# A change to a kernel

A Trainium2 kernel in Tile for eight cores. Each change is traced through the code before it is run; then its result is given, and at the end why.

## The inputs

From the reference program:

~~~python
kernel_name = 'mk_audio_tower_d1_tok_audfeat512_r4_81dd2d'
~~~

The reference program's inputs, by name, type and shape, before any split over the cores:

~~~text
x: bfloat16 [32, 125, 24]
L0_tok_W: bfloat16 [128, 120]
L0_tok_b: bfloat16 [128]
L0_tok_gamma: bfloat16 [128]
L0_tok_beta: bfloat16 [128]
L0_attn_Wq: bfloat16 [128, 128]
L0_attn_bq: bfloat16 [128]
L0_attn_Wk: bfloat16 [128, 128]
L0_attn_bk: bfloat16 [128]
L0_attn_Wv: bfloat16 [128, 128]
L0_attn_bv: bfloat16 [128]
L0_attn_Wo: bfloat16 [128, 128]
L0_attn_bo: bfloat16 [128]
L0_ffn_gate_w: bfloat16 [16, 128]
L0_ffn_re_w1: bfloat16 [16, 128, 512]
L0_ffn_re_b1: bfloat16 [16, 512]
L0_ffn_re_w2: bfloat16 [16, 512, 128]
L0_ffn_re_b2: bfloat16 [16, 128]
L0_ffn_se_w1: bfloat16 [2, 128, 512]
L0_ffn_se_b1: bfloat16 [2, 512]
L0_ffn_se_w2: bfloat16 [2, 512, 128]
L0_ffn_se_b2: bfloat16 [2, 128]
~~~

## The kernel

This version passes the check below.

~~~python
import contextlib
import ml_dtypes
import numpy as np
import concourse.bass as bass
import concourse.tile as tile
from concourse import mybir
BF = mybir.dt.bfloat16
F32 = mybir.dt.float32
ACTF = mybir.ActivationFunctionType
OP = mybir.AluOpType
AX = mybir.AxisListType
T, NB, NT, H, F, E, SH = 121, 4, 484, 128, 512, 16, 2
PN = 2 * T
NE = E + SH
ALL8 = [list(range(8))]
def input_shard_spec():
    return {"x": (("core_a", "core_b", "hbm"), None, None)}
def _consts():
    p = np.arange(128)
    ident = np.eye(128, dtype=np.float32)
    cols = np.zeros((128, 8), np.float32)
    cols[:, 0] = (p // 16) % 2 == 0
    cols[:, 1] = (p // 16) % 2 == 1
    cols[:, 2] = -(p % 32 == 16).astype(np.float32)
    cols[:, 3] = -(p % 32 == 0).astype(np.float32)
    cols[:, 4] = p == 127
    cols[:, 5] = -0.5 * (p != 127)
    a = np.concatenate([ident, cols], 1).astype(ml_dtypes.bfloat16)
    blk = (p[:, None] // 16 == p[None, :] // 16).astype(np.float32)
    cen = ident - 1.0 / 128
    cen0 = cen.copy()
    cen0[:, 127] = 0.0
    mean = np.full((128, 128), 1.0 / 128, np.float32)
    b = np.concatenate([blk, cen, cen0, mean], 1).astype(ml_dtypes.bfloat16)
    return a, b
def kernel(tc, ins, outs):
    nc = tc.nc
    V, S, G, PE = nc.vector, nc.scalar, nc.gpsimd, nc.tensor
    out = outs[0]
    ca_np, cb_np = _consts()
    ca_d = nc.inline_tensor(ca_np, name="ca_tab")
    cb_d = nc.inline_tensor(cb_np, name="cb_tab")
    ET = mybir.EngineType
    with contextlib.ExitStack() as st:
        st.enter_context(tc.manual_schedule(engines={ET.PE, ET.Activation, ET.DVE, ET.SP}))
        cp = st.enter_context(tc.sbuf_pool(name="const", bufs=1))
        wp = st.enter_context(tc.sbuf_pool(name="weights", bufs=1))
        fr = cp.tile([T, NB, 120], BF, name="fr")
        nc.sync.dma_start(out=fr[:], in_=bass.AP(ins["x"][:, :, :].tensor, 0, [[24, T], [3000, NB], [1, 120]]))
        ca = cp.tile([128, 136], BF, name="ca")
        nc.scalar.dma_start(out=ca[:], in_=ca_d[:, :])
        idb = ca[:, 0:128]
        wc = cp.tile([128, 120], BF, name="wc")
        nc.sync.dma_start(out=wc[:], in_=ins["L0_tok_W"][:, :])
        vecs = cp.tile([128, 8], BF, name="vecs")
        def ldvec(eng, i, k):
            eng.dma_start(out=vecs[:, i : i + 1], in_=ins[k][:].rearrange("(p o) -> p o", o=1))
        ldvec(nc.scalar, 0, "L0_tok_b")
        S.preload_act_table_set("natural_log_exp_and_others")
        for i, k in enumerate(("L0_tok_gamma", "L0_tok_beta", "L0_attn_bq", "L0_attn_bk", "L0_attn_bv", "L0_attn_bo")):
            ldvec(G, i + 1, k)
        cb = cp.tile([128, 512], BF, name="cb")
        nc.sync.dma_start(out=cb[:], in_=cb_d[:, :])
        blk, cen, cen0, onem = (cb[:, 128 * i : 128 * i + 128] for i in range(4))
        wa = cp.tile([128, 4, 128], BF, name="wa")
        for i, k in enumerate("qkvo"):
            nc.sync.dma_start(out=wa[:, i, :], in_=ins["L0_attn_W" + k][:, :])
        gw = cp.tile([16, 128], BF, name="gw")
        nc.sync.dma_start(out=gw[:], in_=ins["L0_ffn_gate_w"][:, :])
        w1 = wp.tile([128, NE, F], BF, name="w1")
        w1b = wp.tile([127, NE, F], BF, name="w1b")
        w1p = wp.tile([128, NE, F], BF, name="w1p")
        w2 = wp.tile([128, NE, 4, H], BF, name="w2")
        groups = [("se", 0, 2, 0), ("re", 0, 4, 2), ("re", 4, 8, 6), ("re", 8, 12, 10), ("re", 12, 16, 14)]
        b2 = cp.tile([128, 128], BF, name="b2")
        V.memset(b2[:], 0.0)
        def load_group(pre, lo, hi, s):
            n = hi - lo
            s1 = ins[f"L0_ffn_{pre}_w1"][lo:hi]
            nc.sync.dma_start(out=w1[:, s : s + n, :], in_=s1.rearrange("e p f -> p e f"))
            nc.sync.dma_start(
                out=w1b[:, s : s + n, :],
                in_=bass.AP(s1.tensor, lo * H * F + 127 * F, [[0, 127], [H * F, n], [1, F]]),
            )
            nc.sync.dma_start(out=w1p[127:128, s : s + n, :], in_=ins[f"L0_ffn_{pre}_b1"][lo:hi, :].rearrange("(o e) f -> o e f", o=1))
            nc.sync.dma_start(
                out=w2[:, s : s + n, :, :],
                in_=ins[f"L0_ffn_{pre}_w2"][lo:hi].rearrange("e (p c) h -> p e c h", c=4),
            )
        eps = cp.tile([128, 2], F32, name="eps")
        V.memset(eps[:, 0:1], 1e-5)
        V.memset(eps[:, 1:2], 1e-6)
        eps5, eps6 = eps[:, 0:1], eps[:, 1:2]
        zz = cp.tile([128, 128], BF, name="zz")
        V.memset(zz[:], 0.0)
        PT = cp.tile([128, NB, 8, 128], BF, name="PT")
        V.memset(PT[:, :, :, T:128], 0.0)
        NM = cp.tile([T, NB, 256], BF, name="NM")
        V.memset(NM[:], 0.0)
        vaug = cp.tile([T, NB, 8, 17], BF, name="vaug")
        V.memset(vaug[:], 1.0)
        W18 = cp.tile([T, 4, 128], BF, name="W18")
        V.memset(W18[:], 0.0)
        V.memset(W18[:, :, 16:18], 0.5)
        gbuf = [cp.tile([128, 4, 492], BF, name=f"gb{i}") for i in range(3)]
        for g in gbuf:
            V.memset(g[:, :, NT:492], 0.0)
        wTs = cp.tile([128, 4, 128], BF, name="wTs")
        V.memset(wTs[:], 0.0)
        res = cp.tile([128, 2, 2 * H], BF, name="res")
        V.memset(res[:], 0.0)
        p2 = st.enter_context(tc.psum_pool(name="psL2", bufs=2))
        pa = st.enter_context(tc.psum_pool(name="psA", bufs=1))
        pz = st.enter_context(tc.psum_pool(name="psZ", bufs=1))
        ps = contextlib.ExitStack()
        pb = ps.enter_context(tc.psum_pool(name="psB", bufs=2))
        pc = ps.enter_context(tc.psum_pool(name="psC", bufs=2))
        def mm(o, l, r, start=True, stop=True):
            PE.matmul(o, l, r, start=start, stop=stop)
        acc0 = pz.tile([128, 4, 128], F32, tag="z", name="acc0")
        def warm(n, w=512):
            for _ in range(n):
                mm(acc0[:].rearrange("p j h -> p (j h)")[:, 0:w], idb, cb[:, 0:w])
        hv = [slice(PN * i, PN * i + PN) for i in range(2)]
        h = cp.tile([128, NT], F32, name="h")
        st6 = cp.tile([128, 2, 6], F32, name="st6")
        fT = cp.tile([120, NB, T], BF, name="fT")
        wcT = cp.tile([120, 128], BF, name="wcT")
        vf = cp.tile([128, 8], F32, name="vf")
        cf = cp.tile([128, 8], F32, name="cf")
        idf = cp.tile([128, 128], F32, name="idf")
        me, mo, ce, co, e127, lsc = (cf[:, i : i + 1] for i in range(6))
        cg_, cbe_, bq_, bk_, _, bo_ = (vf[:, i : i + 1] for i in range(1, 7))
        fps = [pb.tile([128, 2, 128], BF, tag="s", name="fps") for q in range(2)]
        wps = pc.tile([128, 128], BF, tag="n", name="wps")
        for b in range(2):
            PE.transpose(fps[0][0:120, b, 0:T], fr[:, b, :], idb[0:T, 0:T])
        PE.transpose(wps[0:120, :], wc[:], idb)
        for b in range(2):
            PE.transpose(fps[1][0:120, b, 0:T], fr[:, 2 + b, :], idb[0:T, 0:T])
        V.tensor_copy(fT[:, 0:2, :], fps[0][0:120, :, 0:T])
        V.tensor_copy(wcT[:], wps[0:120, :])
        V.tensor_copy(fT[:, 2:4, :], fps[1][0:120, :, 0:T])
        V.tensor_copy(vf[:, 0:1], vecs[:, 0:1])
        V.tensor_copy(cf[:], ca[:, 128:136])
        V.tensor_copy(idf[:], idb)
        for q in range(2):
            hps = p2.tile([128, PN], F32, tag="l2", name="hps")
            mm(hps[:], wcT[:], fT[:, 2 * q : 2 * q + 2, :].rearrange("p b t -> p (b t)"))
            S.activation(h[:, hv[q]], hps[:], ACTF.Relu, bias=vf[:, 0:1])
            V.bn_stats(st6[:, q, :], h[:, hv[q]])
        V.tensor_copy(w1[0:1, 0, 0:1], st6[0:1, 1, 0:1])
        stall = cp.tile([128, 8, 12], F32, name="stall")
        with tc.collective(replica_groups=ALL8, shared_outs=[stall[:]], sems=1) as cc:
            (recv,) = cc.sems
            inc = cc.remote_dma_broadcast_einops(stall[:], st6[:].rearrange("p q s -> p (q s)"), remote_sem=recv, repeat="R p f -> S p R f")
            cc.wait_inc(recv, inc, acquire=[stall[:]])
        for g in groups:
            load_group(*g)
        nc.sync.dma_start(out=b2[0:16, :], in_=ins["L0_ffn_re_b2"][:, :])
        nc.sync.dma_start(out=b2[16:18, :], in_=ins["L0_ffn_se_b2"][:, :])
        wT = cp.tile([128, 4, 128], BF, name="wT")
        wTps = pc.tile([128, 4, 128], BF, tag="n", name="wTps")
        for i in range(4):
            PE.transpose(wTps[:, i, :], wa[:, i, :], idb)
        S.activation(wT[:], wTps[:], ACTF.Copy)
        warm(5)
        gwf = cp.tile([16, 128], F32, name="gwf")
        gm = cp.tile([16, 2], F32, name="gm")
        V.tensor_copy(vf[:, 1:7], vecs[:, 1:7])
        V.tensor_reduce(gm[:, 0:1], gw[:], AX.X, OP.add)
        V.tensor_scalar(gm[:, 1:2], gm[:, 0:1], 1.0 / 128, None, OP.mult)
        V.tensor_scalar(gwf[:], gw[:], gm[:, 1:2], None, OP.subtract)
        gps = pb.tile([128, 16], F32, tag="s", name="gps")
        PE.transpose(gps[:], gwf[:], idf[0:16, 0:16])
        bops = pb.tile([128, 2], F32, tag="s", name="bops")
        mm(bops[:, 0:1], wT[:, 3, :], vecs[:, 5:6])
        mm(bops[:, 1:2], cen, vecs[:, 2:3])
        warm(3)
        gwh = cp.tile([128, 16], BF, name="gwh")
        gwl = cp.tile([128, 16], BF, name="gwl")
        bop = cp.tile([128, 2], F32, name="bop")
        ceng = cp.tile([128, 128], BF, name="ceng")
        V.tensor_scalar(ceng[:], cen, cg_, None, OP.mult)
        mv = cp.tile([128, 2], F32, name="mv")
        V.bn_aggr(mv[:], stall[:].rearrange("p r s -> p (r s)"))
        AB = cp.tile([128, 8], F32, name="AB")
        S.activation(AB[:, 2:3], mv[:, 1:2], ACTF.Ln, bias=eps5)
        S.activation(AB[:, 3:4], AB[:, 2:3], ACTF.Exp, scale=-0.5)
        V.tensor_copy(bop[:, 1:2], bops[:, 1:2])
        yb = cp.tile([128, NT], BF, name="yb")
        aT = cp.tile([128, NT], BF, name="aT")
        for p in range(2):
            V.tensor_scalar(yb[:, hv[p]], h[:, hv[p]], mv[:, 0:1], AB[:, 3:4], OP.subtract, OP.mult)
        def norm(srcs, nm, row127, lhs, bias):
            ycs, sqs, y0s, vps, lvs, rss = [], [], [], [], [], []
            for i, src in enumerate(srcs):
                yc = pb.tile([128, PN], F32, tag="s", name="yc")
                mm(yc[:], lhs, src)
                ycs.append(yc)
            for i, src in enumerate(srcs):
                sq = cp.tile([128, PN], BF, name=f"sq{nm}{i}")
                S.activation(sq[:], ycs[i][:], ACTF.Square, **bias)
                sqs.append(sq)
                if row127:
                    y0 = pb.tile([128, PN], F32, tag="s", name="y0")
                    mm(y0[:], cen0, src)
                    y0s.append(y0)
                else:
                    y0s.append(ycs[i])
            warm(1, 256)
            for i in range(len(srcs)):
                vp = pc.tile([128, PN], F32, tag="n", name="vp")
                mm(vp[:], onem, sqs[i][:])
                lv = cp.tile([128, PN], F32, name=f"lv{nm}{i}")
                rs = cp.tile([128, PN], F32, name=f"rs{nm}{i}")
                S.activation(lv[:], vp[:], ACTF.Ln, bias=eps5)
                S.activation(rs[:], lv[:], ACTF.Exp, scale=lsc if row127 else -0.5)
                rss.append(rs)
            return y0s, rss
        y0s, rss = norm([yb[:, hv[p]] for p in range(2)], "a", False, ceng[:], dict(bias=bop[:, 1:2]))
        warm(4)
        V.tensor_copy(gwh[:], gps[:])
        V.tensor_tensor(gwl[:], gps[:], gwh[:], OP.subtract)
        V.tensor_tensor(bop[:, 0:1], bops[:, 0:1], bo_, OP.add)
        V.tensor_tensor(AB[:, 0:1], AB[:, 3:4], cg_, OP.mult)
        V.scalar_tensor_tensor(AB[:, 1:2], mv[:, 0:1], AB[:, 0:1], cbe_, OP.mult, OP.subtract)
        V.tensor_tensor(AB[:, 4:5], bop[:, 0:1], AB[:, 1:2], OP.subtract)
        for p in range(2):
            V.scalar_tensor_tensor(aT[:, hv[p]], y0s[p][:], bop[:, 1:2], rss[p][:], OP.add, OP.mult)
        yres = cp.tile([128, NT], F32, name="yres")
        kT = cp.tile([128, NT], BF, name="kT")
        qT = cp.tile([128, NT], BF, name="qT")
        ks = cp.tile([128, NT], F32, name="ks")
        kr = cp.tile([128, NT], BF, name="kr")
        qh = cp.tile([128, NT], BF, name="qh")
        km = [cp.tile([128, NT], BF, name=f"km{i}") for i in range(2)]
        qm = [cp.tile([128, NT], BF, name=f"qm{i}") for i in range(2)]
        qa = [cp.tile([128, NT], BF, name=f"qa{i}") for i in range(2)]
        otok = cp.tile([T, NB, 128], BF, name="otok")
        orec = cp.tile([T, NB, 8], F32, name="orec")
        oT = cp.tile([128, NT], BF, name="oT")
        h2 = cp.tile([128, NT], F32, name="h2")
        h2b = cp.tile([128, NT], BF, name="h2b")
        h2l = cp.tile([128, NT], BF, name="h2l")
        xT = cp.tile([128, NT], BF, name="xT")
        lgs = cp.tile([16, NT], F32, name="lgs")
        qps, ksps, vps = [], [], []
        for p in range(2):
            kps = p2.tile([128, PN], F32, tag="l2", name="kps")
            mm(kps[:], wT[:, 1, :], aT[:, hv[p]])
            V.tensor_scalar(kT[:, hv[p]], kps[:], bk_, 0.0, OP.add, OP.max)
            qps.append(pb.tile([128, PN], F32, tag="s", name="qps"))
            mm(qps[p][:], wT[:, 0, :], aT[:, hv[p]])
        for p in range(2):
            ksps = pc.tile([128, PN], F32, tag="n", name="ksps")
            mm(ksps[:], blk, kT[:, hv[p]])
            S.activation(qT[:, hv[p]], qps[p][:], ACTF.Relu, bias=bq_)
            S.activation(ks[:, hv[p]], ksps[:], ACTF.Ln, bias=eps6)
            S.activation(kr[:, hv[p]], ks[:, hv[p]], ACTF.Exp, scale=-1.0)
        for p in range(2):
            vps.append(p2.tile([128, 2, 128], F32, tag="l2", name="vps"))
            for b in range(2):
                mm(vps[p][0:T, b, :], aT[:, (2 * p + b) * T : (2 * p + b + 1) * T], wT[:, 2, :])
        warm(2)
        for p in range(2):
            S.activation(vaug[:, 2 * p : 2 * p + 2, :, 0:16], vps[p][0:T, :, :].rearrange("p b (h d) -> p b h d", d=16), ACTF.Copy)
        for i, (m, cc_) in enumerate(((me, ce), (mo, co))):
            V.tensor_scalar(km[i][:], kT[:], m, cc_, OP.mult, OP.add)
        for p in range(2):
            V.tensor_tensor(qh[:, hv[p]], qT[:, hv[p]], kr[:, hv[p]], OP.mult)
            for i, m in enumerate((me, mo)):
                V.tensor_scalar(qm[i][:, hv[p]], qh[:, hv[p]], m, None, OP.mult)
        S.activation(yres[:], h[:], ACTF.Identity, bias=AB[:, 4:5], scale=AB[:, 0:1])
        def scores(p, g):
            sp = (pc if g % 2 else pb).tile([128, 2, 2, 128], F32, tag="n" if g % 2 else "s", name="sp")
            r = slice(32 * g, 32 * g + 32)
            for par in range(2):
                for b in range(2):
                    c = slice((2 * p + b) * T, (2 * p + b + 1) * T)
                    PE.matmul(sp[0:T, b, par, 0:T], qm[par][r, c], kT[r, c], start=True, stop=True, tile_position=(32 * g, 0))
            V.tensor_reduce(NM[:, 2 * p : 2 * p + 2, 32 * g + 16 : 32 * g + 129 : 112], sp[0:T, :, :, 0:T], AX.X, OP.max)
        nmp = [None, None]
        def tmax(p):
            nmp[p] = nmps = pa.tile([128, 2, 2, 128], BF, tag="m", name="nmps")
            for par in range(2):
                for b in range(2):
                    PE.transpose(nmps[:, par, b, 0:T], NM[:, 2 * p + b, par * 128 : par * 128 + 128], idb[0:T, 0:T])
        def addmax(p):
            nmps = nmp[p]
            for par in range(2):
                V.tensor_tensor(
                    qa[par][:, hv[p]].rearrange("p (b t) -> p b t", b=2),
                    nmps[:, par, :, 0:T],
                    qm[par][:, hv[p]].rearrange("p (b t) -> p b t", b=2),
                    OP.add,
                )
        def probs(p, g):
            sp = p2.tile([128, 2, 2, 128], F32, tag="l2", name="sp2")
            r = slice(32 * g, 32 * g + 32)
            for par in range(2):
                for b in range(2):
                    c = slice((2 * p + b) * T, (2 * p + b + 1) * T)
                    PE.matmul(sp[0:T, b, par, 0:T], km[par][r, c], qa[par][r, c], start=True, stop=True, tile_position=(32 * g, 0))
            S.activation(PT[0:T, 2 * p : 2 * p + 2, 2 * g : 2 * g + 2, 0:T], sp[0:T, :, :, 0:T], ACTF.Exp)
        ops = [None, None]
        def pv(p, g):
            if g == 0:
                ops[p] = pc.tile([128, 2, 8, 17], F32, tag="n", name="ops")
            for hh in (2 * g, 2 * g + 1):
                for b in range(2):
                    mm(ops[p][:, b, hh, :], PT[0:T, 2 * p + b, hh, :], vaug[:, 2 * p + b, hh, :])
        def ao1(p):
            bs = slice(2 * p, 2 * p + 2)
            V.reciprocal(orec[:, bs, :], ops[p][0:T, :, :, 16])
            V.tensor_tensor(
                otok[:, bs, :].rearrange("p b (h d) -> p b h d", d=16),
                ops[p][0:T, :, :, 0:16],
                orec[:, bs, :].unsqueeze(3).to_broadcast([T, 2, 8, 16]),
                OP.mult,
            )
        def ao2(p):
            otps = pa.tile([128, 2, 128], BF, tag="m", name="otps")
            for b in range(2):
                PE.transpose(otps[:, b, 0:T], otok[:, 2 * p + b, :], idb[0:T, 0:T])
            V.tensor_copy(oT[:, hv[p]].rearrange("c (b t) -> c b t", b=2), otps[:, :, 0:T])
        wop = [None, None]
        def ao3(p):
            c = hv[p]
            wops = wop[p] = pc.tile([128, PN], F32, tag="n", name="wops")
            mm(wops[:], wT[:, 3, :], oT[:, c])
            V.tensor_tensor(h2b[:, c], wops[:], yres[:, c], OP.add)
        def h2f(p):
            V.tensor_tensor(h2[:, hv[p]], wop[p][:], yres[:, hv[p]], OP.add)
            V.tensor_tensor(h2l[:, hv[p]], h2[:, hv[p]], h2b[:, hv[p]], OP.subtract)
        def jv(t, p):
            return t[:, hv[p]].rearrange("c (q j) -> c j q", j=2)
        ln = [None, None]
        def ln2a(p, mid=None, pre=None):
            if pre:
                pre()
            yc = pb.tile([128, PN], F32, tag="s", name="yc")
            mm(yc[:], cen, h2b[:, hv[p]])
            sq = cp.tile([128, PN], BF, name=f"sqb{p}")
            S.activation(sq[:], yc[:], ACTF.Square)
            if mid:
                mid()
            vp = pc.tile([128, PN], F32, tag="n", name="vp")
            mm(vp[:], onem, sq[:])
            lv = cp.tile([128, PN], F32, name=f"lvb{p}")
            rs = cp.tile([128, PN], F32, name=f"rsb{p}")
            S.activation(lv[:], vp[:], ACTF.Ln, bias=eps5)
            S.activation(rs[:], lv[:], ACTF.Exp, scale=lsc)
            y0 = pb.tile([128, PN], F32, tag="s", name="y0")
            mm(y0[:], cen0, h2b[:, hv[p]])
            ln[p] = [y0, rs]
        def ln2b(p):
            y0, rs = ln[p]
            V.scalar_tensor_tensor(
                xT[:, hv[p]].rearrange("c (j q) -> c q j", j=2),
                y0[:].rearrange("c (q j) -> c q j", j=2),
                e127,
                rs[:].rearrange("c (q j) -> c q j", j=2),
                OP.add,
                OP.mult,
            )
        lgps = [None, None]
        def logits(p):
            lgps[p] = p2.tile([16, PN], F32, tag="l2", name="lgp")
            mm(lgps[p][:], gwh[:], h2b[:, hv[p]], True, False)
            mm(lgps[p][:], gwh[:], h2l[:, hv[p]], False, False)
            mm(lgps[p][:], gwl[:], h2b[:, hv[p]], False, True)
        def logits2(p):
            V.tensor_tensor(lgs[:, hv[p]], lgps[p][:], ln[p][1][0:16, :], OP.mult)
        for g in range(4):
            scores(0, g)
        scores(1, 0)
        tmax(0)
        addmax(0)
        for g in range(1, 4):
            scores(1, g)
            probs(0, g - 1)
        probs(0, 3)
        tmax(1)
        addmax(1)
        pv(0, 0)
        pv(0, 1)
        probs(1, 0)
        probs(1, 1)
        pv(0, 2)
        pv(0, 3)
        ao1(0)
        probs(1, 2)
        probs(1, 3)
        ao2(0)
        pv(1, 0)
        pv(1, 1)
        pv(1, 2)
        ao3(0)
        pv(1, 3)
        ln2a(0, lambda: ao2(1), lambda: ao1(1))
        ao3(1)
        warm(1)
        ln2b(0)
        h2f(0)
        ln2a(1, lambda: warm(1))
        h2f(1)
        mm(acc0[:].rearrange("p j h -> p (j h)"), zz[:], cb[:], True, False)
        def racc(p, j):
            for t in (h2b, h2l):
                mm(acc0[0:T, 2 * p + j, :], jv(t, p)[:, j, :], idb, False, False)
        for j in range(2):
            racc(0, j)
        logits(0)
        S.preload_act_table_set("gelu_and_others")
        ln2b(1)
        V.tensor_scalar(w2[:, 0:2, :, :], w2[:, 0:2, :, :], 0.5, None, OP.mult)
        for s in range(NE):
            G.tensor_tensor(w1p[0:127, s, :], w1[0:127, s, :], w1b[:, s, :], OP.subtract)
        ps.close()
        p1 = st.enter_context(tc.psum_pool(name="psL1", bufs=2))
        lg = cp.tile([T, 4, 16], F32, name="lg")
        t8 = cp.tile([T, 4, 8], F32, name="t8")
        z = cp.tile([T, 4, 16], F32, name="z")
        msk = cp.tile([T, 4, 16], F32, name="msk")
        th = cp.tile([T, 4, 16], F32, name="th")
        den = cp.tile([T, 4, 16], F32, name="den")
        ex = cp.tile([T, 4, 16], F32, name="ex")
        sm = cp.tile([T, 4], F32, name="sm")
        wg = cp.tile([T, 4, 16], F32, name="wg")
        def bc(ap):
            return ap.to_broadcast([T, 4, 16])
        def gate0():
            lps = pa.tile([128, 4, 16], F32, tag="m", name="lps")
            for p in range(2):
                for j in range(2):
                    PE.transpose(lps[0:T, 2 * p + j, :], jv(lgs, p)[:, j, :], idf[0:16, 0:16])
            V.tensor_copy(lg[:], lps[0:T, :, :])
            for j in range(4):
                V.max(t8[:, j, :], lg[:, j, :])
            V.tensor_tensor(z[:], lg[:], bc(t8[:, :, 0:1]), OP.subtract)
            V.tensor_tensor(msk[:], lg[:], bc(t8[:, :, 3:4]), OP.is_ge)
        def gate_exp():
            S.activation(th[:], z[:], ACTF.Tanh, scale=0.5)
        def gate_exp2():
            V.tensor_scalar(den[:], th[:], -1.0, 1.0, OP.mult, OP.add)
            V.reciprocal(den[:], den[:])
            V.scalar_tensor_tensor(ex[:], th[:], 1.0, den[:], OP.add, OP.mult)
        def gate1():
            gate_exp2()
            V.tensor_reduce(sm[:], ex[:], AX.X, OP.add)
            V.reciprocal(sm[:], sm[:])
            V.scalar_tensor_tensor(z[:], ex[:], -1.0, bc(sm[:].unsqueeze(2)), OP.add, OP.mult)
        def gate2():
            gate_exp2()
            V.tensor_tensor(ex[:], ex[:], msk[:], OP.mult)
            V.tensor_reduce(sm[:], ex[:], AX.X, OP.add)
            V.reciprocal(sm[:], sm[:])
            V.tensor_tensor(wg[:], ex[:], bc(sm[:].unsqueeze(2)), OP.mult)
            V.tensor_copy(W18[:, :, 0:16], wg[:])
        def gate3():
            w18ps = pa.tile([128, 4, 128], BF, tag="m", name="w18ps")
            for j in range(4):
                PE.transpose(w18ps[:, j, 0:T], W18[:, j, :], idb[0:T, 0:T])
            V.tensor_copy(wTs[:, :, 0:T], w18ps[:, :, 0:T])
        acc = cp.tile([T, 4, 128], F32, name="acc")
        allr = [cp.tile([128, 8, 2 * H], BF, name=f"allr{p}") for p in range(2)]
        ov = out[:, :, :].rearrange("a t h -> (a t h)").rearrange("(r q p f) -> q p r f", r=8, q=2, p=T)
        units = [(s, None) for s in range(NE - 2)] + [(s, p) for p in range(2) for s in (NE - 2, NE - 1)]
        def l1(u, mid=None):
            s, p = units[u]
            gb = gbuf[u % 3]
            w1v = w1p[:, s, :].rearrange("k (p c) -> k c p", c=4)
            if p is None:
                for hf in range(2):
                    lp = p1.tile([128, 2, 512], F32, tag="l1", name="lp")
                    for c2 in range(2):
                        mm(lp[:, c2, 0:NT], w1v[:, 2 * hf + c2, :], xT[:])
                    if mid and hf:
                        mid()
                    S.activation(gb[:, 2 * hf : 2 * hf + 2, 0:NT], lp[:, :, 0:NT], ACTF.Gelu)
            else:
                lp = p1.tile([128, 4, 256], F32, tag="l1", name="lp")
                for c in range(4):
                    mm(lp[:, c, 0:PN], w1v[:, c, :], xT[:, hv[p]])
                S.activation(gb[:, :, hv[p]], lp[:, :, 0:PN], ACTF.Gelu)
        def l2(u, o, js, first, last):
            s = units[u][0]
            gb = gbuf[u % 3]
            for j in js:
                for c in range(4):
                    mm(o[:, j, :], gb[:, c, j * T : j * T + 128], w2[:, s, c, :], first and c == 0, last and c == 3 and (first or j == 3))
        def finish(p):
            with tc.collective(replica_groups=ALL8, shared_outs=[allr[p][:]], sems=1) as cc:
                (recv,) = cc.sems
                inc = cc.remote_dma_broadcast_einops(allr[p][:], res[:, p, :], remote_sem=recv, repeat="R p f -> S p R f")
                cc.wait_inc(recv, inc, acquire=[allr[p][:]])
            if p == 0:
                nc.sync.dma_start(out=ov[p], in_=allr[p][0:T, :, :])
            else:
                nc.sync.dma_start(out=ov[p][:, 0:4, :], in_=allr[p][0:T, 0:4, :])
                nc.scalar.dma_start(out=ov[p][:, 4:8, :], in_=allr[p][0:T, 4:8, :])
        l1(0)
        logits(1)
        logits2(0)
        logits2(1)
        for j in range(2):
            racc(1, j)
        for u, (s, p) in enumerate(units):
            if u + 1 < len(units):
                l1(u + 1)
            if u == 1:
                gate_exp()
            if u == 0:
                gate0()
                gate_exp()
                gate1()
            if u < 2:
                l2(u, acc0, range(4), False, u == 1)
                if u == 1:
                    gate2()
                    V.tensor_copy(acc[:], acc0[0:T, :, :])
                continue
            js = range(4) if p is None else range(2 * p, 2 * p + 2)
            o = p2.tile([128, 4, 128], F32, tag="l2", name="o")
            l2(u, o, js, True, True)
            e = s - 2
            for j in js:
                dst = acc[:, j, :] if s < NE - 1 else res[0:T, j // 2, (j % 2) * H : (j % 2) * H + H]
                V.scalar_tensor_tensor(dst, o[0:T, j, :], wg[:, j, e : e + 1], acc[:, j, :], OP.mult, OP.add)
            if u == 4:
                gate3()
            if u == 5:
                ob = pa.tile([128, 4, 128], F32, tag="m", name="ob")
                for j in range(4):
                    mm(ob[:, j, :], wTs[:, j, :], b2[:], True, True)
                V.tensor_tensor(acc[:], ob[0:T, :, :], acc[:], OP.add)
            if s == NE - 1:
                finish(p)
~~~

## The check

Each version is built for the chip and then run in the instruction-level simulator with its race detector on. The run must end, and the outputs must be finite and agree with the reference within bounds. A version can fail by a data race, a semaphore race, a deadlock, NaN or inf, wrong values, a read of memory that it has not written, or a refusal by the build. The simulator fills memory that was never written with NaN and refuses most reads of bytes that still belong to an earlier tile. Tile gives a tile its slot at its first write; tiles of one tag take their slots in the order in which the code first writes them, while other ready work may be reordered; a deadlock over slots is found when the kernel is built.

## Change 1, to the kernel above

~~~diff
--- before.py
+++ after.py
@@ -90,6 +90,8 @@
         eps = cp.tile([128, 2], F32, name="eps")
         V.memset(eps[:, 0:1], 1e-5)
         V.memset(eps[:, 1:2], 1e-6)
+        nhalf = cp.tile([128, 1], F32, name="nhalf")
+        V.memset(nhalf[:], -0.5)
         eps5, eps6 = eps[:, 0:1], eps[:, 1:2]
         zz = cp.tile([128, 128], BF, name="zz")
         V.memset(zz[:], 0.0)
@@ -102,13 +104,16 @@
         W18 = cp.tile([T, 4, 128], BF, name="W18")
         V.memset(W18[:], 0.0)
         V.memset(W18[:, :, 16:18], 0.5)
-        gbuf = [cp.tile([128, 4, 492], BF, name=f"gb{i}") for i in range(3)]
+        gbuf = [cp.tile([128, 4, 256], BF, name=f"gb{i}") for i in range(3)]
         for g in gbuf:
-            V.memset(g[:, :, NT:492], 0.0)
+            V.memset(g[:, :, PN:256], 0.0)
+        rsb = cp.tile([T, 2, 128], F32, name="rsb")
+        V.memset(rsb[:], 1.0)
         wTs = cp.tile([128, 4, 128], BF, name="wTs")
         V.memset(wTs[:], 0.0)
-        res = cp.tile([128, 2, 2 * H], BF, name="res")
-        V.memset(res[:], 0.0)
+        res = [cp.tile([128, n, H], BF, name=f"res{i}") for i, n in enumerate((2, 1, 1))]
+        for r_ in res:
+            V.memset(r_[:], 0.0)
         p2 = st.enter_context(tc.psum_pool(name="psL2", bufs=2))
         pa = st.enter_context(tc.psum_pool(name="psA", bufs=1))
         pz = st.enter_context(tc.psum_pool(name="psZ", bufs=1))
@@ -306,7 +311,7 @@
         ops = [None, None]
         def pv(p, g):
             if g == 0:
-                ops[p] = pc.tile([128, 2, 8, 17], F32, tag="n", name="ops")
+                ops[p] = (pa if p else pc).tile([128, 2, 8, 17], F32, tag="m" if p else "n", name="ops")
             for hh in (2 * g, 2 * g + 1):
                 for b in range(2):
                     mm(ops[p][:, b, hh, :], PT[0:T, 2 * p + b, hh, :], vaug[:, 2 * p + b, hh, :])
@@ -327,7 +332,7 @@
         wop = [None, None]
         def ao3(p):
             c = hv[p]
-            wops = wop[p] = pc.tile([128, PN], F32, tag="n", name="wops")
+            wops = wop[p] = (pa if p else pc).tile([128, PN], F32, tag="m" if p else "n", name="wops")
             mm(wops[:], wT[:, 3, :], oT[:, c])
             V.tensor_tensor(h2b[:, c], wops[:], yres[:, c], OP.add)
         def h2f(p):
@@ -336,24 +341,6 @@
         def jv(t, p):
             return t[:, hv[p]].rearrange("c (q j) -> c j q", j=2)
         ln = [None, None]
-        def ln2a(p, mid=None, pre=None):
-            if pre:
-                pre()
-            yc = pb.tile([128, PN], F32, tag="s", name="yc")
-            mm(yc[:], cen, h2b[:, hv[p]])
-            sq = cp.tile([128, PN], BF, name=f"sqb{p}")
-            S.activation(sq[:], yc[:], ACTF.Square)
-            if mid:
-                mid()
-            vp = pc.tile([128, PN], F32, tag="n", name="vp")
-            mm(vp[:], onem, sq[:])
-            lv = cp.tile([128, PN], F32, name=f"lvb{p}")
-            rs = cp.tile([128, PN], F32, name=f"rsb{p}")
-            S.activation(lv[:], vp[:], ACTF.Ln, bias=eps5)
-            S.activation(rs[:], lv[:], ACTF.Exp, scale=lsc)
-            y0 = pb.tile([128, PN], F32, tag="s", name="y0")
-            mm(y0[:], cen0, h2b[:, hv[p]])
-            ln[p] = [y0, rs]
         def ln2b(p):
             y0, rs = ln[p]
             V.scalar_tensor_tensor(
@@ -366,12 +353,18 @@
             )
         lgps = [None, None]
         def logits(p):
-            lgps[p] = p2.tile([16, PN], F32, tag="l2", name="lgp")
+            lgps[p] = (pa if p else p2).tile([16, PN], F32, tag="m" if p else "l2", name="lgp")
             mm(lgps[p][:], gwh[:], h2b[:, hv[p]], True, False)
             mm(lgps[p][:], gwh[:], h2l[:, hv[p]], False, False)
             mm(lgps[p][:], gwl[:], h2b[:, hv[p]], False, True)
         def logits2(p):
             V.tensor_tensor(lgs[:, hv[p]], lgps[p][:], ln[p][1][0:16, :], OP.mult)
+        def zero():
+            mm(acc0[:].rearrange("p j h -> p (j h)"), zz[:], cb[:], True, False)
+        def racc(p):
+            for j in range(2):
+                for t in (h2b, h2l):
+                    mm(acc0[0:T, 2 * p + j, :], jv(t, p)[:, j, :], idb, False, False)
         for g in range(4):
             scores(0, g)
         scores(1, 0)
@@ -386,154 +379,202 @@
         pv(0, 0)
         pv(0, 1)
         probs(1, 0)
-        probs(1, 1)
         pv(0, 2)
         pv(0, 3)
         ao1(0)
+        probs(1, 1)
+        ao2(0)
         probs(1, 2)
+        ao3(0)
+        yc = pb.tile([128, PN], F32, tag="s", name="yc")
+        mm(yc[:], cen, h2b[:, hv[0]])
+        sq = cp.tile([128, PN], BF, name="sqb0")
+        S.activation(sq[:], yc[:], ACTF.Square)
         probs(1, 3)
-        ao2(0)
-        pv(1, 0)
-        pv(1, 1)
-        pv(1, 2)
-        ao3(0)
-        pv(1, 3)
-        ln2a(0, lambda: ao2(1), lambda: ao1(1))
-        ao3(1)
-        warm(1)
+        h2f(0)
+        y0 = pb.tile([128, PN], F32, tag="s", name="y0")
+        mm(y0[:], cen0, h2b[:, hv[0]])
+        vp = pc.tile([128, PN], F32, tag="n", name="vp")
+        mm(vp[:], onem, sq[:])
+        lv = cp.tile([128, PN], F32, name="lvb0")
+        rs0 = cp.tile([128, PN], F32, name="rsb0")
+        S.activation(lv[:], vp[:], ACTF.Ln, bias=eps5)
+        S.activation(rs0[:], lv[:], ACTF.Exp, scale=lsc)
+        ln[0] = [y0, rs0]
+        S.preload_act_table_set("gelu_and_others")
+        for g in range(4):
+            pv(1, g)
+        zero()
+        racc(0)
+        logits(0)
         ln2b(0)
-        h2f(0)
-        ln2a(1, lambda: warm(1))
-        h2f(1)
-        mm(acc0[:].rearrange("p j h -> p (j h)"), zz[:], cb[:], True, False)
-        def racc(p, j):
-            for t in (h2b, h2l):
-                mm(acc0[0:T, 2 * p + j, :], jv(t, p)[:, j, :], idb, False, False)
-        for j in range(2):
-            racc(0, j)
-        logits(0)
-        S.preload_act_table_set("gelu_and_others")
-        ln2b(1)
+        logits2(0)
         V.tensor_scalar(w2[:, 0:2, :, :], w2[:, 0:2, :, :], 0.5, None, OP.mult)
         for s in range(NE):
             G.tensor_tensor(w1p[0:127, s, :], w1[0:127, s, :], w1b[:, s, :], OP.subtract)
         ps.close()
         p1 = st.enter_context(tc.psum_pool(name="psL1", bufs=2))
-        lg = cp.tile([T, 4, 16], F32, name="lg")
-        t8 = cp.tile([T, 4, 8], F32, name="t8")
-        z = cp.tile([T, 4, 16], F32, name="z")
-        msk = cp.tile([T, 4, 16], F32, name="msk")
-        th = cp.tile([T, 4, 16], F32, name="th")
-        den = cp.tile([T, 4, 16], F32, name="den")
-        ex = cp.tile([T, 4, 16], F32, name="ex")
-        sm = cp.tile([T, 4], F32, name="sm")
         wg = cp.tile([T, 4, 16], F32, name="wg")
+        gt = [{n: cp.tile([T, 2, 16], F32, name=f"{n}{p}") for n in ("lg", "z", "msk", "th", "den", "ex")} for p in range(2)]
+        for p in range(2):
+            gt[p]["t8"] = cp.tile([T, 2, 8], F32, name=f"t8{p}")
+            gt[p]["sm"] = cp.tile([T, 2], F32, name=f"sm{p}")
         def bc(ap):
-            return ap.to_broadcast([T, 4, 16])
-        def gate0():
-            lps = pa.tile([128, 4, 16], F32, tag="m", name="lps")
-            for p in range(2):
-                for j in range(2):
-                    PE.transpose(lps[0:T, 2 * p + j, :], jv(lgs, p)[:, j, :], idf[0:16, 0:16])
-            V.tensor_copy(lg[:], lps[0:T, :, :])
-            for j in range(4):
-                V.max(t8[:, j, :], lg[:, j, :])
-            V.tensor_tensor(z[:], lg[:], bc(t8[:, :, 0:1]), OP.subtract)
-            V.tensor_tensor(msk[:], lg[:], bc(t8[:, :, 3:4]), OP.is_ge)
-        def gate_exp():
-            S.activation(th[:], z[:], ACTF.Tanh, scale=0.5)
-        def gate_exp2():
-            V.tensor_scalar(den[:], th[:], -1.0, 1.0, OP.mult, OP.add)
-            V.reciprocal(den[:], den[:])
-            V.scalar_tensor_tensor(ex[:], th[:], 1.0, den[:], OP.add, OP.mult)
-        def gate1():
-            gate_exp2()
-            V.tensor_reduce(sm[:], ex[:], AX.X, OP.add)
-            V.reciprocal(sm[:], sm[:])
-            V.scalar_tensor_tensor(z[:], ex[:], -1.0, bc(sm[:].unsqueeze(2)), OP.add, OP.mult)
-        def gate2():
-            gate_exp2()
-            V.tensor_tensor(ex[:], ex[:], msk[:], OP.mult)
-            V.tensor_reduce(sm[:], ex[:], AX.X, OP.add)
-            V.reciprocal(sm[:], sm[:])
-            V.tensor_tensor(wg[:], ex[:], bc(sm[:].unsqueeze(2)), OP.mult)
-            V.tensor_copy(W18[:, :, 0:16], wg[:])
-        def gate3():
-            w18ps = pa.tile([128, 4, 128], BF, tag="m", name="w18ps")
-            for j in range(4):
-                PE.transpose(w18ps[:, j, 0:T], W18[:, j, :], idb[0:T, 0:T])
-            V.tensor_copy(wTs[:, :, 0:T], w18ps[:, :, 0:T])
-        acc = cp.tile([T, 4, 128], F32, name="acc")
-        allr = [cp.tile([128, 8, 2 * H], BF, name=f"allr{p}") for p in range(2)]
+            return ap.to_broadcast([T, 2, 16])
+        def gate0(p):
+            lps = (pa if p else p2).tile([128, 2, 16], F32, tag="m" if p else "l2", name="lps")
+            for j in range(2):
+                PE.transpose(lps[0:T, j, :], jv(lgs, p)[:, j, :], idf[0:16, 0:16])
+            d = gt[p]
+            V.tensor_copy(d["lg"][:], lps[0:T, :, :])
+            for j in range(2):
+                V.max(d["t8"][:, j, :], d["lg"][:, j, :])
+            V.tensor_tensor(d["z"][:], d["lg"][:], bc(d["t8"][:, :, 0:1]), OP.subtract)
+            V.tensor_tensor(d["msk"][:], d["lg"][:], bc(d["t8"][:, :, 3:4]), OP.is_ge)
+        def gate_exp(p):
+            S.activation(gt[p]["th"][:], gt[p]["z"][:], ACTF.Tanh, scale=0.5)
+        def gate_exp2(p):
+            d = gt[p]
+            V.tensor_scalar(d["den"][:], d["th"][:], -1.0, 1.0, OP.mult, OP.add)
+            V.reciprocal(d["den"][:], d["den"][:])
+            V.scalar_tensor_tensor(d["ex"][:], d["th"][:], 1.0, d["den"][:], OP.add, OP.mult)
+        def gate1(p):
+            gate_exp2(p)
+            d = gt[p]
+            V.tensor_reduce(d["sm"][:], d["ex"][:], AX.X, OP.add)
+            V.reciprocal(d["sm"][:], d["sm"][:])
+            V.scalar_tensor_tensor(d["z"][:], d["ex"][:], -1.0, bc(d["sm"][:].unsqueeze(2)), OP.add, OP.mult)
+        def gate2(p):
+            gate_exp2(p)
+            d = gt[p]
+            V.tensor_tensor(d["ex"][:], d["ex"][:], d["msk"][:], OP.mult)
+            V.tensor_reduce(d["sm"][:], d["ex"][:], AX.X, OP.add)
+            V.reciprocal(d["sm"][:], d["sm"][:])
+            V.tensor_tensor(wg[:, 2 * p : 2 * p + 2, :], d["ex"][:], bc(d["sm"][:].unsqueeze(2)), OP.mult)
+            V.tensor_copy(W18[:, 2 * p : 2 * p + 2, 0:16], wg[:, 2 * p : 2 * p + 2, :])
+        def gate3(p):
+            w18ps = pa.tile([128, 2, 128], BF, tag="m", name="w18ps")
+            for j in range(2):
+                PE.transpose(w18ps[:, j, 0:T], W18[:, 2 * p + j, :], idb[0:T, 0:T])
+            V.tensor_copy(wTs[:, 2 * p : 2 * p + 2, 0:T], w18ps[:, :, 0:T])
+        acc = [cp.tile([T, 2, 128], F32, name=f"acc{p}") for p in range(2)]
+        allr = [cp.tile([128, 8, n * H], BF, name=f"allr{i}") for i, n in enumerate((2, 1, 1))]
         ov = out[:, :, :].rearrange("a t h -> (a t h)").rearrange("(r q p f) -> q p r f", r=8, q=2, p=T)
-        units = [(s, None) for s in range(NE - 2)] + [(s, p) for p in range(2) for s in (NE - 2, NE - 1)]
-        def l1(u, mid=None):
-            s, p = units[u]
+        LAST = 3
+        units = [(s, 0, (0, 1)) for s in range(NE)] + [(s, 1, (0, 1)) for s in range(NE - LAST)]
+        units += [(s, 1, (j,)) for j in range(2) for s in range(NE - LAST, NE)]
+        def l1(u):
+            s, p, js = units[u]
+            n = T * len(js)
+            c0 = PN * p + T * js[0]
+            w1v = w1p[:, s, :].rearrange("k (p c) -> k c p", c=4)
+            lp = p1.tile([128, 4, 256], F32, tag="l1", name="lp")
+            for c in range(4):
+                mm(lp[:, c, 0:n], w1v[:, c, :], xT[:, c0 : c0 + n])
+            S.activation(gbuf[u % 3][:, :, 0:n], lp[:, :, 0:n], ACTF.Gelu)
+        def l2(u, o, first, last):
+            s, p, js = units[u]
             gb = gbuf[u % 3]
-            w1v = w1p[:, s, :].rearrange("k (p c) -> k c p", c=4)
-            if p is None:
-                for hf in range(2):
-                    lp = p1.tile([128, 2, 512], F32, tag="l1", name="lp")
-                    for c2 in range(2):
-                        mm(lp[:, c2, 0:NT], w1v[:, 2 * hf + c2, :], xT[:])
-                    if mid and hf:
-                        mid()
-                    S.activation(gb[:, 2 * hf : 2 * hf + 2, 0:NT], lp[:, :, 0:NT], ACTF.Gelu)
+            for i in range(len(js)):
+                for c in range(4):
+                    mm(o[:, i, :], gb[:, c, i * T : i * T + 128], w2[:, s, c, :], first and c == 0, last and c == 3 and (first or i == 1))
+        def finish(i):
+            with tc.collective(replica_groups=ALL8, shared_outs=[allr[i][:]], sems=1) as cc:
+                (recv,) = cc.sems
+                inc = cc.remote_dma_broadcast_einops(
+                    allr[i][:], res[i][:].rearrange("p j h -> p (j h)"), remote_sem=recv, repeat="R p f -> S p R f"
+                )
+                cc.wait_inc(recv, inc, acquire=[allr[i][:]])
+            if i == 0:
+                nc.sync.dma_start(out=ov[0], in_=allr[0][0:T, :, :])
             else:
-                lp = p1.tile([128, 4, 256], F32, tag="l1", name="lp")
-                for c in range(4):
-                    mm(lp[:, c, 0:PN], w1v[:, c, :], xT[:, hv[p]])
-                S.activation(gb[:, :, hv[p]], lp[:, :, 0:PN], ACTF.Gelu)
-        def l2(u, o, js, first, last):
-            s = units[u][0]
-            gb = gbuf[u % 3]
-            for j in js:
-                for c in range(4):
-                    mm(o[:, j, :], gb[:, c, j * T : j * T + 128], w2[:, s, c, :], first and c == 0, last and c == 3 and (first or j == 3))
-        def finish(p):
-            with tc.collective(replica_groups=ALL8, shared_outs=[allr[p][:]], sems=1) as cc:
-                (recv,) = cc.sems
-                inc = cc.remote_dma_broadcast_einops(allr[p][:], res[:, p, :], remote_sem=recv, repeat="R p f -> S p R f")
-                cc.wait_inc(recv, inc, acquire=[allr[p][:]])
-            if p == 0:
-                nc.sync.dma_start(out=ov[p], in_=allr[p][0:T, :, :])
-            else:
-                nc.sync.dma_start(out=ov[p][:, 0:4, :], in_=allr[p][0:T, 0:4, :])
-                nc.scalar.dma_start(out=ov[p][:, 4:8, :], in_=allr[p][0:T, 4:8, :])
+                o = ov[1][:, :, (i - 1) * H : i * H]
+                nc.sync.dma_start(out=o[:, 0:4, :], in_=allr[i][0:T, 0:4, :])
+                (nc.sync if i == 1 else nc.scalar).dma_start(out=o[:, 4:8, :], in_=allr[i][0:T, 4:8, :])
+        def b2add():
+            ob = pa.tile([128, 2, 128], F32, tag="m", name="ob")
+            for j in range(2):
+                mm(ob[:, j, :], wTs[:, j, :], b2[:], True, True)
+            V.tensor_tensor(acc[0][:], ob[0:T, :, :], acc[0][:], OP.add)
+        vs = cp.tile([T, 4], F32, name="vs")
+        pair1 = {}
+        def p1_sq():
+            yc = pa.tile([128, PN], F32, tag="m", name="yc1")
+            mm(yc[:], cen, h2b[:, hv[1]])
+            pair1["sq"] = sq = cp.tile([128, PN], BF, name="sqb1")
+            S.activation(sq[:], yc[:], ACTF.Square)
+        def p1_var():
+            vp = pa.tile([T, 2], F32, tag="m", name="vp1")
+            sqv = pair1["sq"][:].rearrange("c (q j) -> c j q", j=2)
+            for j in range(2):
+                mm(vp[:, j : j + 1], sqv[:, j, :], onem[:, 0:1])
+            V.tensor_scalar(vs[:, 0:2], vp[:], 1e-5, None, OP.add)
+            G.tensor_tensor(vs[:, 2:4], vs[:, 0:2], nhalf[0:T, :].to_broadcast([T, 2]), OP.pow)
+        def p1_bc():
+            V.tensor_copy(rsb[:, :, 0:127], vs[:, 2:4].unsqueeze(2).to_broadcast([T, 2, 127]))
+        def p1_rs():
+            rp = pa.tile([128, 2, 128], F32, tag="m", name="rp")
+            for j in range(2):
+                mm(rp[:, j, 0:T], rsb[:, j, :], idf[0:T, 0:T])
+            rs1 = cp.tile([128, PN], F32, name="rs1")
+            V.tensor_copy(rs1[:].rearrange("c (q j) -> c j q", j=2), rp[:, :, 0:T])
+            pair1["rs"] = rs1
+        def p1_x():
+            y0 = pa.tile([128, PN], F32, tag="m", name="y01")
+            mm(y0[:], cen0, h2b[:, hv[1]])
+            ln[1] = [y0, pair1["rs"]]
+            ln2b(1)
+        def p1_lg():
+            logits(1)
+            logits2(1)
+        def p1_b2():
+            for j in range(2):
+                mm(acc0[:, 2 + j, :], wTs[:, 2 + j, :], b2[:], False, False)
+        steps = {
+            1: lambda: ao1(1),
+            2: lambda: ao2(1),
+            3: lambda: (ao3(1), h2f(1)),
+            4: lambda: p1_sq(),
+            5: lambda: gate3(0),
+            6: lambda: p1_var(),
+            7: lambda: b2add(),
+            8: lambda: (zero(), racc(1)),
+            9: lambda: p1_bc(),
+            10: lambda: p1_rs(),
+            11: lambda: p1_x(),
+            12: lambda: p1_lg(),
+            13: lambda: gate0(1),
+            14: lambda: (gate_exp(1), gate1(1)),
+            15: lambda: (gate_exp(1), gate2(1)),
+            16: lambda: gate3(1),
+            17: lambda: p1_b2(),
+        }
         l1(0)
-        logits(1)
-        logits2(0)
-        logits2(1)
-        for j in range(2):
-            racc(1, j)
-        for u, (s, p) in enumerate(units):
+        gate0(0)
+        gate_exp(0)
+        gate1(0)
+        for u, (s, p, js) in enumerate(units):
             if u + 1 < len(units):
                 l1(u + 1)
             if u == 1:
-                gate_exp()
-            if u == 0:
-                gate0()
-                gate_exp()
-                gate1()
-            if u < 2:
-                l2(u, acc0, range(4), False, u == 1)
+                gate_exp(0)
+            if s < 2:
+                l2(u, acc0[:, 2 * p : 2 * p + 2, :], False, s == 1)
                 if u == 1:
-                    gate2()
-                    V.tensor_copy(acc[:], acc0[0:T, :, :])
-                continue
-            js = range(4) if p is None else range(2 * p, 2 * p + 2)
-            o = p2.tile([128, 4, 128], F32, tag="l2", name="o")
-            l2(u, o, js, True, True)
-            e = s - 2
-            for j in js:
-                dst = acc[:, j, :] if s < NE - 1 else res[0:T, j // 2, (j % 2) * H : (j % 2) * H + H]
-                V.scalar_tensor_tensor(dst, o[0:T, j, :], wg[:, j, e : e + 1], acc[:, j, :], OP.mult, OP.add)
-            if u == 4:
-                gate3()
-            if u == 5:
-                ob = pa.tile([128, 4, 128], F32, tag="m", name="ob")
-                for j in range(4):
-                    mm(ob[:, j, :], wTs[:, j, :], b2[:], True, True)
-                V.tensor_tensor(acc[:], ob[0:T, :, :], acc[:], OP.add)
-            if s == NE - 1:
-                finish(p)
+                    gate2(0)
+                if s == 1:
+                    V.tensor_copy(acc[p][:], acc0[0:T, 2 * p : 2 * p + 2, :])
+            else:
+                o = p2.tile([128, 2, 128], F32, tag="l2", name="o")
+                l2(u, o, True, True)
+                e = s - 2
+                for i, j in enumerate(js):
+                    if s < NE - 1:
+                        dst = acc[p][:, j, :]
+                    else:
+                        dst = res[0][0:T, j, :] if p == 0 else res[1 + j][0:T, 0, :]
+                    V.scalar_tensor_tensor(dst, o[0:T, i, :], wg[:, 2 * p + j, e : e + 1], acc[p][:, j, :], OP.mult, OP.add)
+                if s == NE - 1:
+                    finish(0 if p == 0 else 1 + js[0])
+            if u in steps:
+                steps[u]()
~~~

### Trace

1. The hunks, in order.
 - `nhalf` [128,1] F32 is added and memset to -0.5.
 - `gbuf` narrows to 256 columns with 242:256 zeroed. `rsb` [T,2,128] is set to 1.0. `res` becomes three tiles.
 - `ops[1]` and `wops` for p=1 move from `pc` tag "n" to `pa` tag "m".
 - `ln2a` is deleted, `logits(1)` moves to `pa`, and `zero` and `racc(p)` become functions.
 - The middle is reordered. Pair 0 is normalised inline, and pair 1 is left to a table `steps` inside the unit loop.
 - Gate tiles, `acc` and `allr` are split. `units` has 39 entries, and there are three final collectives.
 - Pair 1's rsqrt becomes a GpSimd `OP.pow` and an fp32 matmul broadcast.

2. Unit indices. u=0..17 are (s, pair 0), 18..32 are s=0..14 of pair 1, 33..35 are s=15,16,17 with js=(0,), and 36..38 are the same with js=(1,). Steps 1..17 all fall in the pair-0 part. Does `l1` read pair 1's `xT` too early? The first such read is `l1(18)`, called at u=17. `xT[:, hv[1]]` is written by `p1_x` at u=11, so the write comes first in the code.

3. Producers of pair 1.
 - `ao1(1)` at u=1 reads `ops[1]`, which the four `pv(1, g)` filled before the loop.
 - `ao2` writes `oT` at 2; `ao3` and `h2f` write `h2b` and `h2l` at 3.
 - `p1_sq` at 4 and `racc(1)` at 8 read them.
 - `vs[:, 0:2]` comes at 6, and `vs[:, 2:4]` from GpSimd in the same step. `rsb` is filled at 9, `rs1` at 10, and `ln[1]` is set at 11, before `logits2(1)` at 12.
 - `lgs` is then read by `gate0(1)` at 13, `wg` and `W18` are written at 15, and `wTs[:, 2:4]` at 16, before `p1_b2` at 17.
 Each name is filled before its read.

4. Is the single `pa` slot caught in a cycle? First writes after the scores run: nmps(0), nmps(1), otps(0), ops[1], then otps(1) at 2, wops(1) at 3, yc1 at 4, w18ps at 5, vp1 at 6, ob at 7, rp at 10, y01 at 11, lgp(1) at 12, lps(1) at 13, w18ps at 16. The long life is `ops[1]`, up to `ao1(1)` at u=1. `gate0(0)` lies in that span and takes `p2` through `(pa if p else p2)`. At u=1 DVE runs `gate2(0)` and the `acc[0]` copy before `ao1(1)`; these need Tanh and `l2(1)`, both issued earlier in the code. At every other step the last reader is written before the next `pa` writer. No wait points forward.

5. Tags "s", "n" and "l2". `wops(0)` and `vp` follow `ops[0]` in `pc`, two slots; `vp` needs the slot of `ops[0]`, whose last read is `ao1(0)`, earlier. `wops(0)` is last read by `h2f(0)`, also before `vp`. `yc` and `y0` share `pb`, and `ln2b(0)` reads `y0` before `ps.close()`. In `p2`, lgp(0) is read by `logits2(0)` before lps(0) and every `o`. Banks: p2 2, pa 1, pz 1, and p1 two tiles of 4 x 256 x 4 = 4096 B, so 4 banks; total 8.

6. The shared accumulator `acc0`. `zero()` writes 512 columns on 128 partitions with start, `racc(0)` adds to blocks 0 and 1, and `l2(0)` and `l2(1)` add into `acc0[:, 0:2]`. The `acc[0]` copy is at u=1. At u=8 a second `zero()` restarts the whole bank. Does it destroy something live? Blocks 2 and 3 hold only zeros then, and blocks 0 and 1 are already copied out, with the PE write ordered behind the DVE read by tile tracking. Then racc(1), p1_b2 at 17, and `l2` at 18 and 19 all run with start False. The Trainium skill's PSUM page says a matmul without the first flag adds where the bit is set. All columns of all four quadrants were set by `zero`, so these sums accumulate. The copy to `acc[1]` is at u=19.

7. Stop flags. `last and c == 3 and (first or i == 1)` stops only block 1 of a pair, so block 0 is read without its own stop. The PSUM page states that the last flag has no effect on hardware. Whether a builder check objects to restarting an unstopped block is not shown on the printed lines.

8. `gbuf` width. `l2` reads `i * T : i * T + 128`: 0:128 and 121:249, below 256. For two-column-block units 0:242 is written and 242:256 is zero. For a single block, n=121 and columns 121:128 hold a previous unit's finite gelu values. They feed only output partitions 121..127, which `o[0:T]` leaves out. `xT` offset c0 = 242 + 121 = 363 for the last j, ending at 484.

9. Arithmetic of the new normalisation. `sqv[:, j, :]` as lhsT against `onem[:, 0:1]` gives sum/128 per token on 121 partitions. Adding 1e-5 and raising to -0.5 replaces Ln and Exp. `rsb[:, :, 127]` stays 1.0, as exp(0) gave for row 127 through `lsc`. `mm(rp[:, j, 0:T], rsb[:, j, :], idf[0:T, 0:T])` yields rp[c,j,q] = rsb[q,j,c]; `rs1` is written in "c j q", column 2q+j, the token order of `h2b`. The second start in the `vp` and `rp` banks clears bits, not data, and neither result accumulates.

10. Operand legality. The GpSimd pow reads `vs` and `nhalf`, both SBUF F32; `vp` in PSUM is taken by VectorE. Reading and writing separate columns of `vs` is harmless. The Trainium skill does not say whether GpSimd accepts pow in a tensor-tensor instruction. The broadcast [T,1] to [T,2] is well formed. Both matmul operands are F32. Square runs after the gelu preload; the Trainium skill's ScalarE page has a back-end pass place a load where a function needs one, so no wrong table follows.

11. Outputs. `res[0]` is [128,2,128], `res[1]` and `res[2]` [128,1,128], all zeroed. `finish(0)` comes at u=17, `finish(1)` at 35, `finish(2)` at 38, each after its last `res` write. Each has its own `allr` and its own context with `sems=1`, waiting on its own `inc`. `ov[1][:, :, (i - 1) * H : i * H]` gives token 2p+j its half of f, and [T,4,128] matches both sides.

12. Tile names. `acc0` now names an SBUF tile in `cp` besides the PSUM tile in `pz`; the pools and tags differ. `rsb`, `rsb0`, `rs1` and `sqb1` are distinct in `cp`.

13. Weighing. Order, slots, accumulation and shapes close. What stays open is builder acceptance of the GpSimd pow and of the restarted group. The riskiest new access is the second `zero()` over `acc0`, closed by `V.tensor_copy(acc[p][:], acc0[0:T, 2 * p : 2 * p + 2, :])` at u=1. The forecast is a pass.

Verdict before the run: it passes the check (chance of passing: 77 in 100).

### Result

The version passed the check.

## Why change 1 passed

A near version deadlocked:

~~~text
concourse.bass_interp.DeadlockException: Deadlock detected!
Tile lps_603 (needed by I-604, InstMatmult from kernel.py::425) is waiting for a slot of tag 'm' of pool 'psA' (bufs=1); all of that tag's slots are held by ops_522.
If the tiles on a line above must be live at the same time, raise bufs= for their tag or give some of them another tag.
Core 0, ins I-605, InstMatmult from kernel.py::425 deadlocked waiting for instruction I-604, InstMatmult from kernel.py::425 to start in instruction I-605
Core 0, ins I-606, InstTensorCopy from kernel.py::427 deadlocked waiting for instruction I-604, InstMatmult from kernel.py::425 to complete in instruction I-606
[cut]
~~~

From that version to this one:

~~~diff
--- before.py
+++ after.py
@@ -360,4 +360,6 @@
         def logits2(p):
             V.tensor_tensor(lgs[:, hv[p]], lgps[p][:], ln[p][1][0:16, :], OP.mult)
+        def zero():
+            mm(acc0[:].rearrange("p j h -> p (j h)"), zz[:], cb[:], True, False)
         def racc(p):
             for j in range(2):
@@ -403,5 +405,5 @@
         for g in range(4):
             pv(1, g)
-        mm(acc0[:].rearrange("p j h -> p (j h)"), zz[:], cb[:], True, False)
+        zero()
         racc(0)
         logits(0)
@@ -421,5 +423,5 @@
             return ap.to_broadcast([T, 2, 16])
         def gate0(p):
-            lps = pa.tile([128, 2, 16], F32, tag="m", name="lps")
+            lps = (pa if p else p2).tile([128, 2, 16], F32, tag="m" if p else "l2", name="lps")
             for j in range(2):
                 PE.transpose(lps[0:T, j, :], jv(lgs, p)[:, j, :], idf[0:16, 0:16])
@@ -476,5 +478,5 @@
             for i in range(len(js)):
                 for c in range(4):
-                    mm(o[:, i, :], gb[:, c, i * T : i * T + 128], w2[:, s, c, :], first and c == 0, last and c == 3)
+                    mm(o[:, i, :], gb[:, c, i * T : i * T + 128], w2[:, s, c, :], first and c == 0, last and c == 3 and (first or i == 1))
         def finish(i):
             with tc.collective(replica_groups=ALL8, shared_outs=[allr[i][:]], sems=1) as cc:
@@ -537,5 +539,5 @@
             6: lambda: p1_var(),
             7: lambda: b2add(),
-            8: lambda: racc(1),
+            8: lambda: (zero(), racc(1)),
             9: lambda: p1_bc(),
             10: lambda: p1_rs(),
@@ -558,5 +560,5 @@
                 gate_exp(0)
             if s < 2:
-                l2(u, acc0[:, 2 * p : 2 * p + 2, :], False, False)
+                l2(u, acc0[:, 2 * p : 2 * p + 2, :], False, s == 1)
                 if u == 1:
                     gate2(0)
~~~

The easiest place to break was the single slot of tag "m" in `psA`. `pv(1, g)` gives that slot to `ops[1]`, and its last reader `ao1(1)` is issued only by `steps` at u=1. `gate0(0)` stands before the unit loop, so a tile it took from `pa` would need the slot while `ops` still held it.

The near version did that with `lps = pa.tile([128, 2, 16], F32, tag="m", name="lps")`. Its message names the pair: `lps_603` waits for tag 'm' of `psA` (bufs=1), held by `ops_522`. VectorE's copy of `lps` (I-606) waits for that matmul (I-604) and stands before `ao1(1)` in VectorE's order, so the slot is never released. The rule comes from the message and the check's slot statement: a slot is given at first write, in code order.

Here `(pa if p else p2)` sends pair 0's `lps` to `p2` tag "l2", where `logits2(0)` has already read `lgp`. Pair 1's `lps` uses `pa` at u=13, after `logits2(1)` at u=12.

The near diff also adds the second `zero()`, moves the stop flags and passes `s == 1`. The near run stopped on slots, so no printed run shows what those edits prevent. By the PSUM page, `zero()` sets the bits of the whole bank, so the later start-False matmuls add.

The trace in hindsight. The forecast was right. Step 4 decided it: it named the long life of `ops[1]` and the line that moves `gate0(0)` to `p2`. False words: step 4, "First writes after the scores run: nmps(0), nmps(1)": `tmax(0)` stands before `scores(1, g)` for g=1..3, so nmps(0) comes before those scores. Step 1, "`zero` and `racc(p)` become functions": `racc(p, j)` was a function already and only loses its `j`. Step 7, "stops only block 1 of a pair": this holds only where `first` is False, on `acc0`; for the `o` tiles `first` is True and every block gets its stop. The pass settles the two doubts left open in steps 7 and 10 for the build and simulator: the GpSimd pow and the restarted group are accepted. Their behaviour on a chip was not run.

To carry over. When work is deferred past other code and its PSUM tile sits in a one-slot tag, list every first write of that tag between the tile's first write and its last reader, including calls that stand before the loop.
